# A change to a kernel

A Trainium2 kernel in raw Bass. Each change is traced through the code before it is run; then its result is given, and at the end why.

## The inputs

The reference program's inputs, by name, type and shape:

~~~text
L0_attn_x: float32 [2, 512, 256]
L0_attn_Wq: float32 [2048, 256]
L0_attn_Wk: float32 [2048, 256]
L0_attn_Wv: float32 [2048, 256]
L0_attn_Wo: float32 [256, 2048]
L0_ffn_router_w: float32 [32, 256]
L0_ffn_gate_w: float32 [32, 96, 256]
L0_ffn_up_w: float32 [32, 96, 256]
L0_ffn_down_w: float32 [32, 256, 96]
L1_attn_w_norm: float32 [256]
L1_attn_W_in: float32 [256, 1024]
L1_attn_conv_w: float32 [4, 512]
L1_attn_conv_b: float32 [512]
L1_attn_W_xp: float32 [512, 160]
L1_attn_W_dt: float32 [128, 512]
L1_attn_b_dt: float32 [512]
L1_attn_A_log: float32 [512, 16]
L1_attn_D: float32 [512]
L1_attn_W_out: float32 [512, 256]
L1_ffn_gate_cp: float32 [2033]
L1_ffn_up_cp: float32 [2033]
L1_ffn_down_cp: float32 [2033]
L2_attn_nu_log: float32 [32]
L2_attn_theta_log: float32 [32]
L2_attn_B_re: float32 [32, 256]
L2_attn_B_im: float32 [32, 256]
L2_attn_C_re: float32 [256, 32]
L2_attn_C_im: float32 [256, 32]
L2_attn_D: float32 [256]
L2_ffn_lut: float32 [16]
L2_ffn_gate_idx: int32 [688, 256]
L2_ffn_up_idx: int32 [688, 256]
L2_ffn_down_idx: int32 [256, 688]
L3_attn_w_q: float32 [256, 2048]
L3_attn_b_q: float32 [2048]
L3_attn_w_k: float32 [256, 2048]
L3_attn_b_k: float32 [2048]
L3_attn_w_v: float32 [256, 2048]
L3_attn_b_v: float32 [2048]
L3_attn_w_o: float32 [2048, 256]
L3_attn_b_o: float32 [256]
L3_ffn_router_scale: float32 [256]
L3_ffn_gate_w: float32 [256, 8]
L3_ffn_gate_up: float32 [8, 256, 512]
L3_ffn_down: float32 [8, 256, 256]
L3_ffn_per_expert_scale: float32 [8]
~~~

## The kernel

This version passes the check below. Parts that the changes do not touch are left out, as marked.

~~~python
from contextlib import ExitStack
import numpy as np
import concourse.bass as bass
from concourse import mybir
FP32 = mybir.dt.float32
FP32R = mybir.dt.float32r
BF16 = mybir.dt.bfloat16
INT32 = mybir.dt.int32
ACT = mybir.ActivationFunctionType
ALU = mybir.AluOpType
AXIS = mybir.AxisListType
P = 128
BATCH, T, D = 2, 512, 256
NT = T // P
# ... lines 15 to 23 left out
CH, NS, RANK, TAPS = 512, 16, 128, 4
KC = CH // P
# ... lines 26 to 38 left out
        self.sem = ctx.enter_context(nc.semaphore(name))
        self.base = 0
    def at(self, n):
        return self.base + n
    def close(self, n):
        self.base = self.base + n
class Chain:
    def __init__(self, eng, count, start=0):
        self.eng, self.count, self.start, self.n = eng, count, start, 0
    def link(self, instruction):
        instruction.then_inc(self.count.sem, 1)
        self.n += 1
    def wait(self):
        self.eng.wait_ge(self.count.sem, self.count.at(self.start + self.n))
    def all(self, instruction):
        self.link(instruction)
        self.wait()
class Machine:
    def __init__(self, nc, ctx, dram):
        self.nc, self.ctx, self.dram = nc, ctx, dram
        self.signals = {}
        sb = lambda name, shape, dt=FP32: ctx.enter_context(nc.sbuf_tensor(name, shape, dt))
# ... lines 61 to 67 left out
        self.ident = sb("ident", [P, P])
# ... lines 69 to 80 left out
    def sig(self, name):
        if name not in self.signals:
            self.signals[name] = Signal(self.nc, self.ctx, name)
        return self.signals[name]
# ... lines 85 to 95 left out
def reciprocal_root(nc, chain, rs):
# ... lines 97 to 99 left out
    chain.all(nc.vector.tensor_scalar(rs[:, 4], rs[:, 4], -0.5, 1.5, ALU.mult, ALU.add))
    chain.all(nc.vector.tensor_tensor(rs[:, 3], rs[:, 2], rs[:, 4], ALU.mult))
def prepare(m):
    nc, dram = m.nc, m.dram
    with ExitStack() as local_ctx:
        sb = m.local(local_ctx)
# ... lines 106 to 115 left out
        constants = [
            (m.ident[:], dram["ident"]), (m.ident_bf[:], dram["ident_bf"]), (m.mask_bf[:], dram["mask_bf"]),
            (m.bo_row[:, 0, :], dram["bo"]), (m.bo_row[:, 1, :], dram["bo"]),
            (lru_in[:], dram["lru_in"]), (lru_sign[:], dram["lru_sign"]), (lru_fold[:], dram["lru_fold"]),
        ]
        with nc.Block() as block:
            @block.sync
            def _(sp):
                for dst, src in constants:
                    sp.dma_start(dst, src).then_inc(loaded.sem, 16)
            @block.scalar
            def _(act):
                act.wait_ge(loaded.sem, loaded.at(16 * len(constants)))
                chain = Chain(act, act_chain)
                chain.all(nc.scalar.activation(lru[:, 0:1], lru_in[:, 0:1], ACT.Abs))
                chain.all(nc.scalar.activation(lru[:, 1:2], lru[:, 0:1], ACT.Exp, scale=-1.0))
                nc.scalar.activation(lru[:, 3:4], lru_in[:, 1:2], ACT.Exp).then_inc(lru_act.sem, 1)
                chain.all(nc.scalar.activation(lru[:, 2:3], lru[:, 1:2], ACT.Ln, bias=1.0))
                act.wait_ge(lru_dve.sem, lru_dve.at(1))
                chain.all(nc.scalar.activation(lru[:, 5:6], lru[:, 4:5], ACT.Identity, bias=lru[:, 2:3]))
                chain.all(nc.scalar.activation(lru[:, 6:7], lru[:, 5:6], ACT.Exp))
                nc.scalar.activation(lru[:, 7:8], lru[:, 6:7], ACT.Exp, scale=-1.0).then_inc(lru_act.sem, 1)
                act.wait_ge(lru_dve.sem, lru_dve.at(2))
                nc.scalar.activation(lru[:, 14:15], lru[:, 12:13], ACT.Sin)
                nc.scalar.activation(lru[:, 15:16], lru[:, 13:14], ACT.Sin).then_inc(lru_act.sem, 1)
                act.wait_ge(lru_dve.sem, lru_dve.at(3))
                nc.scalar.activation(m.lru_gamma[:], lru[:, 17:18], ACT.Sqrt)
                act_chain.close(chain.n)
            @block.vector
            def _(dve):
# ... lines 146 to 157 left out
                chain.all(nc.vector.scalar_tensor_tensor(lru[:, 9:10], lru[:, 8:9], -c1, lru[:, 3:4], ALU.mult, ALU.add))
                chain.all(nc.vector.scalar_tensor_tensor(lru[:, 10:11], lru[:, 8:9], -c2, lru[:, 9:10], ALU.mult, ALU.add))
                chain.all(nc.vector.scalar_tensor_tensor(lru[:, 11:12], lru[:, 8:9], -c3, lru[:, 10:11], ALU.mult, ALU.add))
                fold_turn(nc, chain, lru, 11, 16, 18)
                chain.all(nc.vector.tensor_scalar(lru[:, 19:20], lru[:, 16:17], float(np.pi / 2), None, ALU.add))
# ... lines 163 to 169 left out
                chain.all(nc.vector.tensor_scalar(lru[:, 22:23], lru[:, 21:22], -1.0, 1.0, ALU.mult, ALU.add))
# ... lines 171 to 180 left out
                for c in range(2):
# ... lines 182 to 184 left out
                    chain.all(nc.vector.tensor_tensor(blend[:, 2 + c], blend[:, 0], blend[:, 1], ALU.add))
# ... lines 186 to 192 left out
class SplineRows:
    def __init__(self, m, ctx):
        sb = m.local(ctx)
# ... lines 196 to 203 left out
    def make(self, pool, interlude):
        m, nc = self.m, self.m.nc
        load = lambda n: pool.dma_start(self.coef[:, n % 2], m.dram["spline_coef"][n])\
            .then_inc(self.coef_loaded[n % 2].sem, 16)
        pool.dma_start(self.points[:], m.dram["spline_points"]).then_inc(self.loaded.sem, 16)
# ... lines 209 to 212 left out
        for n in range(8):
            pool.wait_ge(self.coef_loaded[n % 2].sem, self.coef_loaded[n % 2].at(16 * (n // 2 + 1)))
            rows = self.rows[:, n]
            for j in range(WINDOW):
                for w in range(3):
                    out = self.term[:, j % 2, w] if j else rows[:, w]
                    chain.link(nc.gpsimd.tensor_scalar(out, self.coef[:, n % 2, j], self.points[:, n, w, j:j + 1],
                                                       1.0, ALU.mult, ALU.mult))
                chain.wait()
                if j == WINDOW // 2:
                    interlude(2 * n)
                if j:
                    chain.link(nc.gpsimd.tensor_tensor(rows, rows, self.term[:, j % 2], ALU.add))
            chain.wait()
# ... lines 227 to 233 left out
    def turn(self):
        m, nc = self.m, self.m.nc
        turned, stored = m.sig("rows_turned"), m.sig("turned_stored")
        with nc.Block() as block:
            @block.tensor
            def _(pe):
                for n in range(8):
                    if n >= 2:
                        pe.wait_ge(stored.sem, stored.at(n - 1))
                    for w in range(3):
                        for k in range(KD):
                            at = ((w % 2) * 2 + k) * P
                            last = nc.tensor.transpose(m.banks[:, 2 * (n % 2) + w // 2, at:at + P],
                                                       self.rows[:, n, w, k * P:(k + 1) * P], m.ident[:])
                    last.then_inc(turned.sem, 1)
            @block.scalar
            def _(act):
                for n in range(8):
                    act.wait_ge(turned.sem, turned.at(n + 1))
                    half, q = divmod(n, 4)
                    b = 2 * (n % 2)
                    for w in range(2):
                        out = m.spline_gu[:, :, w, half * 512:(half + 1) * 512]
                        out = out.rearrange("p k (c q) -> p k q c", q=4)[:, :, q, :]
                        src = m.banks[:, b, w * 2 * P:(w + 1) * 2 * P].rearrange("p (k c) -> p k c", k=KD)
                        nc.scalar.activation(out, src, ACT.Copy)
                    src = m.banks[:, b + 1, 0:2 * P].rearrange("p (k c) -> p k c", k=KD)
                    nc.scalar.activation(m.spline_down[:, 2 * q:2 * q + 2, half * P:(half + 1) * P], src, ACT.Copy)\
                      .then_inc(stored.sem, 1)
        turned.close(8)
        stored.close(8)
class TableWeights:
    LINKS = 4 + LUT // 2 + 7 + 1
    def __init__(self, m, ctx):
        sb = m.local(ctx)
# ... lines 269 to 273 left out
        self.carrier = sb("carrier", [P, 3])
# ... lines 275 to 277 left out
    def load(self, sp, g, par):
        src = self.m.dram["lut_idx"][bass.ds(g, 1)].rearrange("a p f -> (a p) f")
        sp.dma_start(self.idx[:, par], src).then_inc(self.idx_loaded[par].sem, 16)
    def start(self, sp):
        sp.dma_start(self.table[:], self.m.dram["lut"].broadcast_to([P, LUT])).then_inc(self.loaded.sem, 16)
# ... lines 283 to 286 left out
    def part(self, dve, g, par, pair, quarter):
        nc, chain = self.m.nc, Chain(dve, self.chain, self.LINKS * g)
        carry = lambda n: nc.vector.memset(self.carrier[:, n:n + 1], 0.0)
# ... lines 290 to 292 left out
        if quarter == 0:
            dve.wait_ge(self.idx_loaded[par].sem, self.idx_loaded[par].at(16 * (pair + 1)))
            for b in range(4):
                ins = nc.vector.tensor_scalar(bits[:, b], self.idx[:, par], 1 << b, None, ALU.bitwise_and)
                chain.link(ins)
        if quarter == 1:
            chain.wait()
            dve.sem_inc(self.read.sem, 1)
            for j in range(LUT // 2):
                chain.link(nc.vector.tensor_scalar(tree[:, j], bits[:, 0], self.delta[:, j:j + 1],
                                                   self.table[:, 2 * j:2 * j + 1], ALU.mult, ALU.add))
        if quarter == 2:
            chain.wait()
            carry(0)
            for a in (0, 2, 4, 6):
                chain.link(nc.vector.copy_predicated(tree[:, a], bits[:, 1], tree[:, a + 1]))
        if quarter == 3:
            chain.wait()
            carry(1)
            for a in (0, 4):
                chain.link(nc.vector.copy_predicated(tree[:, a], bits[:, 2], tree[:, a + 2]))
            chain.wait()
            carry(2)
            chain.link(nc.vector.copy_predicated(tree[:, 0], bits[:, 3], tree[:, 4]))
            chain.wait()
            chain.link(nc.vector.tensor_copy(self.m.lut_w[:, bass.ds(g * LUT_CHUNK, LUT_CHUNK)], tree[:, 0]))
    def close(self):
        self.loaded.close(17)
        self.chain.close(GROUPS * self.LINKS)
        self.read.close(GROUPS)
        for s in self.idx_loaded:
            s.close(16 * GROUPS // 2)
def fold_turn(nc, chain, v, src, dst, tmp):
    chain.all(nc.vector.tensor_scalar(v[:, tmp:tmp + 1], v[:, src:src + 1], float(np.pi), -TWO_PI,
                                      ALU.is_gt, ALU.mult))
    chain.all(nc.vector.tensor_tensor(v[:, dst:dst + 1], v[:, src:src + 1], v[:, tmp:tmp + 1], ALU.add))
    chain.all(nc.vector.tensor_scalar(v[:, tmp:tmp + 1], v[:, dst:dst + 1], -float(np.pi), TWO_PI,
                                      ALU.is_lt, ALU.mult))
    chain.all(nc.vector.tensor_tensor(v[:, dst:dst + 1], v[:, dst:dst + 1], v[:, tmp:tmp + 1], ALU.add))
def normalise(m, b, layer):
# ... lines 333 to 336 left out
    with ExitStack() as local_ctx:
        sb = m.local(local_ctx)
        extra = sb("extra", [P, NT, D])
        skip = sb("skip", [P, D])
        with nc.Block() as block:
            @block.sync
            def _(sp):
                if layer == 0:
                    sp.dma_start(m.x[:], m.dram["x"][b].rearrange("(t p) d -> p t d", p=P)).then_inc(loaded.sem, 16)
                if layer == 3:
                    sp.dma_start(skip[:], m.dram["lru_d"].broadcast_to([P, D])).then_inc(loaded.sem, 16)
            @block.vector
            def _(dve):
# ... lines 350 to 352 left out
                if layer:
                    for h in range(2):
                        x_pair = m.x[:, 2 * h:2 * h + 2].rearrange("p t d -> p (t d)")
                        chain.link(nc.vector.tensor_tensor(x_pair, x_pair, m.acc[:, h, :], ALU.add))
                    if layer == 2:
                        chain.wait()
                        chain.link(nc.vector.tensor_tensor(m.x[:], m.x[:], m.xn[:], ALU.add))
                    if layer == 3:
                        chain.link(nc.vector.tensor_tensor(extra[:], m.xn[:],
                                                           skip[:].unsqueeze(1).broadcast_to([P, NT, D]), ALU.mult))
                        chain.wait()
                        chain.link(nc.vector.tensor_tensor(m.x[:], m.x[:], extra[:], ALU.add))
                    chain.wait()
                for t in range(NT):
                    chain.link(nc.vector.bn_stats(m.stats[:, t], m.x[:, t]))
                chain.wait()
                for t in range(NT):
                    chain.link(nc.vector.bn_aggr(m.mv[:, t], m.stats[:, t]))
                chain.wait()
                nc.vector.tensor_scalar(m.rs[:, 0], m.mv[:, :, 1], 1e-5, None, ALU.add).then_inc(stepped.sem, 1)
# ... lines 373 to 384 left out
            @block.scalar
            def _(act):
                act.wait_ge(stepped.sem, stepped.at(1))
                nc.scalar.activation(m.rs[:, 1], m.rs[:, 0], ACT.Sqrt).then_inc(rooted.sem, 1)
                for k in range(KD):
                    act.wait_ge(turned.sem, turned.at(k + 1))
                    nc.scalar.activation(m.xnT[:, k], m.banks[:, k, :], ACT.Copy)
                    nc.scalar.activation(m.xnT_parts[0][:, k], m.banks[:, k, :], ACT.Copy)\
                      .then_inc(high_ready.sem, 1)
            @block.tensor
            def _(pe):
                for k in range(KD):
                    for t in range(NT):
                        pe.wait_ge(normed.sem, normed.at(t + 1))
                        last = nc.tensor.transpose(m.banks[:, k, t * P:(t + 1) * P],
                                                   m.xn[:, t, k * P:(k + 1) * P], m.ident[:])
                    last.then_inc(turned.sem, 1)
# ... lines 402 to 409 left out
def attention(m, layer, spline=None):
    nc = m.nc
    rotary = layer == 0
    heads_dram = m.dram[f"heads{layer}"]
# ... lines 414 to 424 left out
    with ExitStack() as local_ctx:
        sb = m.local(local_ctx)
# ... lines 427 to 446 left out
        bias_of = lambda h, which: biases[:, bass.ds(h, 1), which:which + 1].rearrange("p a n -> p (a n)")
# ... lines 448 to 455 left out
        with nc.Block() as block:
            @block.sync
            def _(sp):
                def load(h, par):
                    sp.dma_start(raw[par][:], head_rows(heads_dram, h)).then_inc(loaded[par].sem, 16)
                load(0, 0)
                if rotary:
                    sp.dma_start(rope_cos[:], m.dram["rope_cos"]).then_inc(rope_loaded.sem, 16)
                    sp.dma_start(rope_sin[:], m.dram["rope_sin"]).then_inc(rope_loaded.sem, 16)
                else:
                    sp.dma_start(biases[:], m.dram["biases3"]).then_inc(rope_loaded.sem, 16)
                load(1, 1)
                with sp.Fori(0, HEADS // 2 - 1) as i:
                    for par in range(2):
                        h = 2 * i + par
                        sp.wait_ge(qkv_split.sem, qkv_split.at(h + 1))
                        sp.wait_ge(wo_split.sem, wo_split.at(h + 1))
                        load(h + 2, par)
            @block.tensor
            def _(pe):
# ... lines 476 to 506 left out
                def turn():
                    for k in range(NT):
                        out = score_tile(3 - k)
                        for i in range(k, NT):
                            last = nc.tensor.transpose(out[:, (i - k) * P:(i - k + 1) * P],
                                                       prob_tile(i)[:, k * P:(k + 1) * P], m.ident[:])
# ... lines 513 to 568 left out
                with pe.Fori(0, HEADS // 2 - 1) as i:
# ... lines 570 to 576 left out
            @block.vector
            def _(dve):
                def spread_qk(h, par, at):
                    if not rotary:
                        for which in range(2):
                            dve.wait_ge(qk_high.sem, qk_high.at(2 * h + which + 1))
                            last = nc.vector.scalar_tensor_tensor(
                                qkT_low[:, which], qk_psum[:, which], bias_of(h, which),
                                qkT[:, which].bitcast(FP32), ALU.add, ALU.subtract)
# ... lines 586 to 594 left out
                    chain.link(nc.vector.tensor_tensor(rot[0:32, 0], qk_psum[32:64], sin(32), ALU.mult))
                    chain.link(nc.vector.tensor_tensor(rot[32:64, 0], qk_psum[0:32], sin(0), ALU.mult))
                    cos = rope_cos[:].unsqueeze(1).broadcast_to([64, 2, T])
                    chain.link(nc.vector.tensor_tensor(rot[:, 1], qk_psum[0:64], cos, ALU.mult))
                    chain.wait()
                    nc.vector.tensor_tensor(qkT[0:64], rot[:, 0], rot[:, 1], ALU.add).then_inc(qk_ready.sem, 1)
                def softmax(h, at):
                    chain = Chain(dve, dve_chain, at)
                    for n, i in enumerate((3, 2, 1, 0)):
                        if n < 3:
                            dve.wait_ge(scored.sem, scored.at(3 * h + n + 1))
                        chain.link(nc.vector.reduce_max(row_max[:, i:i + 1], score_tile(i), AXIS.X))
                    chain.wait()
# ... lines 608 to 615 left out
                def store_low(h):
# ... lines 617 to 626 left out
                    else:
                        last = nc.vector.scalar_tensor_tensor(yT_low[:], v_psum, bias_of(h, 2), yT[:].bitcast(FP32),
                                                              ALU.add, ALU.subtract)
# ... lines 630 to 633 left out
                with dve.Fori(0, HEADS // 2 - 1) as i:
# ... lines 635 to 645 left out
            @block.scalar
            def _(act):
# ... lines 648 to 697 left out
                with act.Fori(0, HEADS // 2 - 1) as i:
# ... lines 699 to 704 left out
            @block.gpsimd
            def _(pool):
                def low(columns, high, split, h, par):
                    pool.wait_ge(high.sem, high.at(h + 1))
                    nc.gpsimd.tensor_tensor(parts[par][1][:, columns], raw[par][:, columns],
                                            parts[par][0][:, columns].bitcast(FP32), ALU.subtract)                      .then_inc(split.sem, 1)
                low_qkv = lambda h, par: low(slice(0, QKV), qkv_high, qkv_split, h, par)
                low_wo = lambda h, par: low(slice(QKV, QKV + D), wo_high, wo_split, h, par)
                def lows(h, par):
                    low_qkv(h + 2, par)
                    low_wo(h + 1, 1 - par)
                low_qkv(0, 0)
                low_wo(0, 0)
                low_qkv(1, 1)
                if spline:
                    spline.make(pool, lambda h: lows(h, h % 2) if h < HEADS - 2 else None)
                else:
                    with pool.Fori(0, HEADS // 2 - 1) as i:
                        for par in range(2):
                            lows(2 * i + par, par)
                low_wo(HEADS - 1, 1)
# ... lines 726 to 742 left out
def head_rows(dram, h):
    return dram[bass.ds(h, 1)].rearrange("a p f -> (a p) f")
# ... lines 745 to 748 left out
def gated_mlp_engines(m, shape, sb, first_bank, gate_up, down, scale_of, split):
# ... lines 750 to 752 left out
    F, R = shape.cols, len(shape.rows)
# ... lines 754 to 789 left out
    def turn(pe, n, par):
        pe.wait_ge(hidden_ready.sem, hidden_ready.at(n + 1))
        for r, rows in enumerate(shape.rows):
            last = nc.tensor.transpose(turned_psum(par)[0:rows, r], hidden[par][:, r * P:r * P + rows], m.ident[:])
        last.then_inc(hidden_turned.sem, 1)
    def add(pe, n, t, par, gpar):
# ... lines 796 to 838 left out
    def close():
        n = NT * shape.groups
        for s in (gate_done, gated, hidden_ready, hidden_turned, hiddenT_ready, added):
            s.close(n)
        if split:
            low_ready.close(n)
    m.store_low = store_low
    return multiply, turn, add, activate, store_turned, gate, close, gate_done, added
def mixture(m, layer, with_table=False):
# ... lines 848 to 850 left out
    F, R = shape.cols, len(shape.rows)
    experts_dram, router_dram = m.dram[f"experts{layer}"], m.dram[f"router{layer}"]
# ... lines 853 to 862 left out
    with ExitStack() as local_ctx:
        sb = m.local(local_ctx)
# ... lines 865 to 878 left out
        scale_of = lambda g, t, e: weight[:, t, bass.ds(g * shape.experts + e, 1)]
        multiply, turn, add, activate, store_turned, gate, close, gate_done, added = gated_mlp_engines(
# ... lines 881 to 886 left out
        with nc.Block() as block:
            @block.sync
            def _(sp):
                def load(g, gpar):
                    sp.dma_start(raw[gpar][:], head_rows(experts_dram, g)).then_inc(experts_loaded[gpar].sem, 16)
                sp.dma_start(router[:], router_dram).then_inc(loaded.sem, 16)
                if layer == 3:
                    sp.dma_start(router_scale[:], m.dram["router_scale"]).then_inc(loaded.sem, 16)
                    sp.dma_start(per_expert[:], m.dram["per_expert"].broadcast_to([P, E])).then_inc(loaded.sem, 16)
                if table:
                    table.start(sp)
                for g in range(2):
                    load(g, g)
                    if table:
                        table.load(sp, g, g)
                with sp.Fori(0, GROUPS // 2 - 1) as i:
                    for gpar in range(2):
                        g = 2 * i + gpar
                        sp.wait_ge(gu_split.sem, gu_split.at(g + 1))
                        sp.wait_ge(down_split.sem, down_split.at(g + 1))
                        load(g + 2, gpar)
                        if table:
                            sp.wait_ge(table.read.sem, table.read.at(g + 1))
                            table.load(sp, g + 2, gpar)
            @block.tensor
            def _(pe):
# ... lines 913 to 921 left out
                def step(n, c, pair):
# ... lines 923 to 929 left out
                    if not (isinstance(n, int) and n == 0):
# ... lines 931 to 933 left out
                        add(pe, n - 1, prev % NT, prev % 2, prev // NT)
# ... lines 935 to 937 left out
                with pe.Fori(0, GROUPS // 2 - 1) as i:
# ... lines 939 to 942 left out
                add(pe, ITEMS - 1, NT - 1, 1, 1)
            @block.vector
            def _(dve):
                chain = Chain(dve, dve_chain)
                chain.link(nc.vector.memset(logits[:, :, E:], -3e38))
                dve.wait_ge(loaded.sem, loaded.at(16 * n_loads))
                if layer == 3:
# ... lines 950 to 954 left out
                    nc.vector.tensor_scalar(m.rs[:, 0], square_sum[:], 1.0 / D, 1e-6, ALU.mult, ALU.add)\
# ... lines 956 to 965 left out
                for t in range(NT):
                    chain.link(nc.vector.max(top[:, t], logits[:, t]))
                chain.wait()
                chain.link(nc.vector.tensor_tensor(expd[:], logits[:, :, 0:E],
                                                   top[:, :, 0:1].broadcast_to([P, NT, E]), ALU.subtract))
                chain.wait()
                chain.all(nc.vector.memset(top[:, :, TOP:], -3e38))
                for t in range(NT):
                    chain.link(nc.vector.match_replace(replaced[:, t], top[:, t], logits[:, t], 3e38))
                chain.wait()
# ... lines 976 to 1002 left out
                with dve.Fori(0, GROUPS // 2 - 1) as i:
# ... lines 1004 to 1008 left out
            @block.scalar
            def _(act):
# ... lines 1011 to 1054 left out
                with act.Fori(0, GROUPS // 2 - 1) as i:
# ... lines 1056 to 1059 left out
            @block.gpsimd
            def _(pool):
                def low(columns, high, split, g, gpar):
                    pool.wait_ge(high.sem, high.at(g + 1))
                    nc.gpsimd.tensor_tensor(parts[gpar][1][:, columns], raw[gpar][:, columns],
                                            parts[gpar][0][:, columns].bitcast(FP32), ALU.subtract)\
                      .then_inc(split.sem, 1)
                low_gu = lambda g, gpar: low(slice(0, GU), gu_high, gu_split, g, gpar)
                low_down = lambda g, gpar: low(slice(GU, GU + R * D), down_high, down_split, g, gpar)
                low_gu(0, 0)
                low_down(0, 0)
                low_gu(1, 1)
                with pool.Fori(0, GROUPS // 2 - 1) as i:
                    low_down(2 * i + 1, 1)
                    low_gu(2 * i + 2, 0)
                    low_down(2 * i + 2, 0)
                    low_gu(2 * i + 3, 1)
                low_down(GROUPS - 1, 1)
# ... lines 1078 to 1092 left out
def state_space(m):
    nc, dram = m.nc, m.dram
    loaded, in_weights = m.sig("ss_loaded"), m.sig("ss_in_loaded")
    square_step, stepped, rooted = m.sig("square_step"), m.sig("ln_var"), m.sig("ln_root")
    scaled, turned, xmT_ready = m.sig("ln_normed"), m.sig("ln_turned"), m.sig("xmT_ready")
    projected, xs_ready, z_ready = m.sig("ss_projected"), m.sig("xs_ready"), m.sig("z_ready")
    conv_ready, u_ready = m.sig("conv_ready"), m.sig("u_ready")
    low_rank, dt_in, bc_split = m.sig("low_rank"), m.sig("dt_in"), m.sig("bc_split")
    spread, b_stored, c_stored = m.sig("bc_spread"), m.sig("b_stored"), m.sig("c_stored")
    dt_done, dt_parts = m.sig("dt_done"), m.sig("dt_parts")
    softplus_step, delta_ready = m.sig("softplus_step"), m.sig("delta_ready")
    decay_ready, scanned, product_ready, summed = (m.sig("decay_ready"), m.sig("scanned"), m.sig("product_ready"),
                                                   m.sig("summed"))
# ... lines 1106 to 1122 stand in the diff
        w_norm, A = sb("w_norm", [P, KD]), sb("A", [P, KC, NS])
# ... lines 1124 to 1132 stand in the diff
            m, shape, sb, 0, lambda g, k: m.spline_gu[:, k, :, bass.ds(g * D, D)],
            lambda g, r: m.spline_down[:, bass.ds(2 * g + r, 1), :].rearrange("p a d -> p (a d)"), None, False)
# ... lines 1135 to 1141 stand in the diff
            @block.sync
            def _(sp):
                sp.dma_start(w_in, dram["w_in"]).then_inc(in_weights.sem, 16)
                for dst, src in loads:
                    sp.dma_start(dst, src).then_inc(loaded.sem, 16)
            @block.tensor
            def _(pe):
                for k in range(KD):
                    for t in range(NT):
                        pe.wait_ge(scaled.sem, scaled.at(t + 1))
                        last = nc.tensor.transpose(m.banks[:, k, t * P:(t + 1) * P], xm[:, t, k * P:(k + 1) * P],
                                                   m.ident[:])
# ... lines 1154 to 1156 left out
                for c in range(2 * KC):
                    if c >= 2:
                        if c - 2 < KC:
                            pe.wait_ge(xs_ready.sem, xs_ready.at(c - 1))
                        else:
                            pe.wait_ge(z_ready.sem, z_ready.at(c - 1 - KC))
                    for k in range(KD):
                        last = nc.tensor.matmul(m.banks[:, 4 + c % 2, :], w_in[:, k, c * P:(c + 1) * P], xmT[:, k],
                                                start=k == 0, stop=k == KD - 1)
                    last.then_inc(projected.sem, 1)
                pe.wait_ge(loaded.sem, loaded.at(16 * len(loads)))
                for k in range(KC):
                    pe.wait_ge(u_ready.sem, u_ready.at(k + 1))
                    nc.tensor.matmul(m.banks[:, 0, :], w_xp[:, k, 0:RANK], u[:, k], start=k == 0, stop=k == KC - 1)
                    last = nc.tensor.matmul(m.banks[0:2 * NS, 1, :], w_xp[:, k, RANK:], u[:, k],
                                            start=k == 0, stop=k == KC - 1)
                last.then_inc(low_rank.sem, 1)
                pe.wait_ge(dt_in.sem, dt_in.at(1))
                pe.wait_ge(z_ready.sem, z_ready.at(KC))
                for c in range(KC):
                    if c >= 2:
                        pe.wait_ge(dt_parts.sem, dt_parts.at(c - 1))
                    nc.tensor.matmul(m.banks[:, 4 + c % 2, :], w_dt[:, c * P:(c + 1) * P], rank_in[:],
                                     start=True, stop=True).then_inc(dt_done.sem, 1)
                pe.wait_ge(bc_split.sem, bc_split.at(1))
                for n in range(NS):
                    for which, stored in ((0, b_stored), (1, c_stored)):
                        if n >= 2:
                            pe.wait_ge(stored.sem, stored.at(n - 1))
                        nc.tensor.matmul(m.banks[:, 2 * which + n % 2, :], select[:, which * NS + n, :], split[:],
                                         start=True, stop=True).then_inc(spread.sem, 1)
                pe.wait_ge(b_stored.sem, b_stored.at(NS))
                pe.wait_ge(c_stored.sem, c_stored.at(NS))
                pe.wait_ge(dt_parts.sem, dt_parts.at(KC))
                pe.sem_inc(summed.sem, PRODUCTS)
                with pe.Fori(0, KC) as c:
                    pe.wait_ge(y_taken.sem, y_taken.at(c + 1))
                    for n in range(NS):
                        pe.wait_ge(product_ready.sem, product_ready.at(NS * c + n + 1))
# ... lines 1196 to 1209 stand in the diff
                        last = nc.tensor.matmul(m.acc_tile(t), yg[:, t * P:(t + 1) * P],
                                                w_out[:, bass.ds(c, 1), :].rearrange("p a d -> p (a d)"),
                                                start=False, stop=False, skip_group_check=True)
                    last.then_inc(joined.sem, 1)
            @block.scalar
            def _(act):
                for t in range(NT):
                    nc.scalar.activation(squares, m.xn[:, t], ACT.Square, accum_out=square_sum[:, t:t + 1])\
                      .then_inc(square_step.sem, 1)
                    act.wait_ge(square_step.sem, square_step.at(t + 1))
                act.wait_ge(stepped.sem, stepped.at(1))
                nc.scalar.activation(m.rs[:, 1], m.rs[:, 0], ACT.Sqrt).then_inc(rooted.sem, 1)
                act.wait_ge(loaded.sem, loaded.at(16 * len(loads)))
                for k in range(KD):
                    act.wait_ge(turned.sem, turned.at(k + 1))
                    nc.scalar.activation(xmT[:, k], m.banks[:, k, :], ACT.Copy, scale=w_norm[:, k:k + 1])\
                      .then_inc(xmT_ready.sem, 1)
                for c in range(KC):
                    act.wait_ge(projected.sem, projected.at(c + 1))
                    nc.scalar.activation(xp[:, c, TAPS - 1:], m.banks[:, 4 + c % 2, :], ACT.Copy)\
                      .then_inc(xs_ready.sem, 1)
                for c in range(KC):
                    act.wait_ge(projected.sem, projected.at(KC + c + 1))
                    nc.scalar.activation(silu_z[:, c], m.banks[:, 4 + c % 2, :], ACT.Silu).then_inc(z_ready.sem, 1)
                for c in range(KC):
# ... lines 1235 to 1237 left out
                nc.scalar.activation(rank_in[:], m.banks[:, 0, :], ACT.Copy).then_inc(dt_in.sem, 1)
                for c in range(KC):
# ... lines 1240 to 1243 left out
                act.wait_ge(dt_parts.sem, dt_parts.at(KC))
                nc.scalar.activation(du, du, ACT.Exp, scale=-1.0).then_inc(softplus_step.sem, 1)
                nc.scalar.activation(A[:], A[:], ACT.Exp).then_inc(softplus_step.sem, 1)
                act.wait_ge(softplus_step.sem, softplus_step.at(2))
                nc.scalar.activation(du, du, ACT.Ln, bias=1.0).then_inc(softplus_step.sem, 1)
                for n in range(NS):
                    act.wait_ge(spread.sem, spread.at(2 * n + 1))
                    nc.scalar.activation(Bs[:, n], m.banks[:, n % 2, :], ACT.Copy).then_inc(b_stored.sem, 1)
                act.wait_ge(delta_ready.sem, delta_ready.at(1))
                with act.Fori(0, KC) as c:
                    for n in range(NS):
                        act.wait_ge(scanned.sem, scanned.at(NS * c + n + 1))
                        nc.scalar.activation(decay[:, n % DECAYS],
# ... lines 1257 to 1269 stand in the diff
                chain = Chain(dve, dve_chain)
                dve.wait_ge(square_step.sem, square_step.at(NT))
                nc.vector.tensor_scalar(m.rs[:, 0], square_sum[:], 1.0 / D, 1e-5, ALU.mult, ALU.add)\
                  .then_inc(stepped.sem, 1)
                dve.wait_ge(stepped.sem, stepped.at(1))
                dve.wait_ge(rooted.sem, rooted.at(1))
                reciprocal_root(nc, chain, m.rs)
                for t in range(NT):
                    nc.vector.tensor_scalar(xm[:, t], m.xn[:, t], m.rs[:, 3, t:t + 1], None, ALU.mult)\
                      .then_inc(scaled.sem, 1)
                dve.wait_ge(loaded.sem, loaded.at(16 * len(loads)))
                chain.all(nc.vector.memset(xp[:, :, 0:TAPS - 1], 0.0))
                conv = delta
                for c in range(KC):
                    dve.wait_ge(xs_ready.sem, xs_ready.at(c + 1))
                    chain.all(nc.vector.tensor_scalar(conv[:, c], xp[:, c, 0:T], vec[:, c, 0:1], vec[:, c, 4:5],
                                                      ALU.mult, ALU.add))
                    for j in range(1, TAPS):
                        last = nc.vector.scalar_tensor_tensor(conv[:, c], xp[:, c, j:j + T], vec[:, c, j:j + 1],
                                                              conv[:, c], ALU.mult, ALU.add)
# ... lines 1290 to 1293 left out
                bc = m.banks[0:2 * NS, 1, :]
                chain.all(nc.vector.tensor_copy(split[0:2 * NS], bc))
                chain.all(nc.vector.tensor_tensor(rest, bc, split[0:2 * NS], ALU.subtract))
                chain.all(nc.vector.tensor_copy(mid[:], rest))
                chain.link(nc.vector.tensor_copy(split[2 * NS:4 * NS], mid[:]))
                chain.link(nc.vector.tensor_tensor(split[4 * NS:6 * NS], rest, mid[:], ALU.subtract))
                chain.wait()
                nc.vector.memset(rest[:, 0:1], 0.0).then_inc(bc_split.sem, 1)
                dve.wait_ge(softplus_step.sem, softplus_step.at(3))
                chain.link(nc.vector.tensor_scalar(A[:], A[:], -1.0, None, ALU.mult))
                chain.all(nc.vector.tensor_tensor(delta[:], delta[:], du, ALU.add))
                chain.all(nc.vector.tensor_tensor(du, delta[:], u[:], ALU.mult))
                nc.vector.memset(rest[:, 0:1], 0.0).then_inc(delta_ready.sem, 1)
                for n in range(NS):
                    dve.wait_ge(spread.sem, spread.at(2 * n + 2))
                    nc.vector.tensor_copy(Cs[:, n], m.banks[:, 2 + n % 2, :]).then_inc(c_stored.sem, 1)
                dve.wait_ge(c_stored.sem, c_stored.at(NS))
                dve.wait_ge(b_stored.sem, b_stored.at(NS))
                dve.sem_inc(scanned.sem, DECAYS)
                dve.sem_inc(y_taken.sem, 1)
                ahead = chain.n
                with dve.Fori(0, KC) as c:
# ... lines 1316 to 1336 stand in the diff
                            nc.vector.scalar_tensor_tensor(hidden[t % 2][:], blended[t % 2][:], 0.5,
# ... lines 1338 to 1348 stand in the diff
                     (z_ready, KC), (conv_ready, KC), (u_ready, KC), (low_rank, 1), (dt_in, 1), (bc_split, 1),
                     (spread, 2 * NS), (b_stored, NS), (c_stored, NS), (dt_done, KC), (dt_parts, KC),
                     (softplus_step, 3), (delta_ready, 1), (decay_ready, KC * NS), (scanned, KC * NS + DECAYS),
                     (product_ready, KC * NS), (summed, KC * NS + PRODUCTS), (y_taken, KC + 1), (gated_y, KC),
                     (joined, KC)):
            s.close(n)
def clear_acc(m, pe):
    for h in range(2):
        m.nc.tensor.matmul(m.acc[:, h, :], m.one_row[:], m.zero_row[:], start=True, stop=False,
                           skip_group_check=True)
def linear_recurrence(m):
    nc, dram = m.nc, m.dram
# ... lines 1361 to 1365 left out
    with ExitStack() as local_ctx:
        sb = m.local(local_ctx)
# ... lines 1368 to 1371 left out
        multiply, turn, add, activate, store_turned, gate, close, gate_done, _ = gated_mlp_engines(
# ... lines 1373 to 1375 left out
        with nc.Block() as block:
            @block.sync
            def _(sp):
                sp.dma_start(w_b[:], dram["lru_b"]).then_inc(loaded.sem, 16)
                sp.dma_start(w_c[:], dram["lru_c"]).then_inc(loaded.sem, 16)
            @block.tensor
            def _(pe):
                clear_acc(m, pe)
                pe.wait_ge(loaded.sem, loaded.at(32))
                for k in range(KD):
                    last = nc.tensor.matmul(lru_psum, w_b[:, k], m.xnT[:, k], start=k == 0, stop=k == KD - 1)
                last.then_inc(projected.sem, 1)
                for s in range(STEPS):
                    pe.wait_ge(h_ready.sem, h_ready.at(s + 1))
                    shift = 1 << s
                    nc.tensor.matmul(lru_psum[:, shift:], m.lru_step[:, s], h[:, 0:T - shift], start=True, stop=True)\
                      .then_inc(stepped.sem, 1)
                pe.wait_ge(h_ready.sem, h_ready.at(STEPS + 1))
                for t in range(NT):
                    nc.tensor.matmul(m.acc_tile(t), h[:, t * P:(t + 1) * P], w_c[:], start=False, stop=False,
                                     skip_group_check=True)
                multiply(0, 0, 0)
                for n in range(ITEMS):
                    if n + 1 < ITEMS:
                        multiply((n + 1) % NT, (n + 1) % 2, (n + 1) // NT)
                    turn(pe, n, n % 2)
                    if n:
                        add(pe, n - 1, (n - 1) % NT, (n - 1) % 2, (n - 1) // NT)
                add(pe, ITEMS - 1, NT - 1, 1, 1)
            @block.vector
            def _(dve):
                dve.wait_ge(loaded.sem, loaded.at(32))
                dve.wait_ge(projected.sem, projected.at(1))
                nc.vector.tensor_scalar(w_c[STATES:], w_c[STATES:], -1.0, None, ALU.mult)
                nc.vector.tensor_scalar(h[:], lru_psum, m.lru_gamma[:], None, ALU.mult).then_inc(h_ready.sem, 1)
                for s in range(STEPS):
                    dve.wait_ge(h_ready.sem, h_ready.at(s + 1))
                    dve.wait_ge(stepped.sem, stepped.at(s + 1))
                    shift = 1 << s
                    nc.vector.tensor_tensor(h[:, shift:], h[:, shift:], lru_psum[:, shift:], ALU.add)\
                      .then_inc(h_ready.sem, 1)
                for n in range(ITEMS):
                    gate(dve, n, None, n % NT, n % 2)
            @block.scalar
            def _(act):
                for n in range(ITEMS):
                    activate(act, n, n % 2)
                    if n:
                        store_turned(act, n - 1, (n - 1) % 2)
                store_turned(act, ITEMS - 1, 1)
# ... lines 1426 to 1429 left out
def finish(m, b, out, add_mixer=True):
    nc = m.nc
    joined, stored = m.sig("sequence_joined"), m.sig("sequence_stored")
    with nc.Block() as block:
        @block.vector
        def _(dve):
            for h in range(2):
                x_pair = m.x[:, 2 * h:2 * h + 2].rearrange("p t d -> p (t d)")
                nc.vector.tensor_tensor(x_pair, x_pair, m.acc[:, h, :], ALU.add).then_inc(joined.sem, 1)
        @block.sync
        def _(sp):
            for h in range(2):
                sp.wait_ge(joined.sem, joined.at(h + 1))
                sp.dma_start(out[b, h * 2 * P:(h + 1) * 2 * P].rearrange("(t p) d -> p t d", p=P),
                             m.x[:, 2 * h:2 * h + 2]).then_inc(stored.sem, 16)
            sp.wait_ge(stored.sem, stored.at(32))
    joined.close(2)
    stored.close(32)
def clear_stage(m):
    with m.nc.Block() as block:
        @block.tensor
        def _(pe):
            clear_acc(m, pe)
STOP = 4
def hybrid_stack_kernel(nc, dram, out):
    with ExitStack() as ctx:
        m = Machine(nc, ctx, dram)
# ... lines 1457 to 1477 left out
def shape_constants():
    f32, bf16 = np.float32, np.dtype("bfloat16")
    out = {"ident": np.eye(P, dtype=f32), "ident_bf": np.eye(P).astype(bf16)}
# ... lines 1481 to 1487 left out
    rows = np.arange(6 * NS)[:, None, None] % (2 * NS) == np.arange(2 * NS)[None, :, None]
    out["select"] = np.broadcast_to(rows, (6 * NS, 2 * NS, P)).astype(bf16)
# ... lines 1490 to 1493 left out
    base, frac, at = spline_grid()
# ... lines 1495 to 1510 left out
    at = i - 1 - base[:, None]
# ... lines 1512 to 1518 left out
def laid_out(v):
# ... lines 1520 to 1548 left out
    out["w_xp"] = by_rows(v["L1_attn_W_xp"])
    out["w_dt"] = v["L1_attn_W_dt"]
    out["w_out"] = by_rows(v["L1_attn_W_out"])
    vec = np.concatenate([v["L1_attn_conv_w"], v["L1_attn_conv_b"][None], v["L1_attn_b_dt"][None],
                          v["L1_attn_D"][None]])
    out["ss_vec"] = np.ascontiguousarray(vec.reshape(7, KC, P).transpose(2, 1, 0))
    out["a_log"] = by_rows(v["L1_attn_A_log"])
    base, _, _ = spline_grid()
# ... lines 1557 to 1572 left out
def kernel(**inputs):
# ... lines 1574 to 1579 left out
    dram = {name[3:]: nc.dram_tensor(name, a.shape, mybir.dt.from_np(a.dtype), kind="ExternalInput").ap()
            for name, a in arrays.items()}
    out = nc.dram_tensor("out", (BATCH, T, D), FP32, kind="ExternalOutput").ap()
    hybrid_stack_kernel(nc, dram, out)
    result = run_bass_kernel_spmd(nc, [arrays], core_ids=[0])
    return result.results[0]["out"]
~~~

## The check

Each version is built for the chip and then run in the instruction-level simulator with its race detector on. The run must end, and the outputs must be finite and agree with the reference within bounds. A version can fail by a data race, a semaphore race, a deadlock, NaN or inf, wrong values, a read of memory that it has not written, or a refusal by the build. The simulator fills memory that was never written with NaN and refuses most reads of bytes that still belong to an earlier tile.

## Change 1, to the kernel above

~~~diff
--- before.py
+++ after.py
@@ -1106,17 +1106,21 @@
     y_taken, gated_y, joined = m.sig("y_taken"), m.sig("gated_y"), m.sig("joined")
     dve_chain = m.sig("dve_chain")
     shape = Hidden(KC, D, (P, P), 1, ACT.Tanh)
-    DECAYS, PRODUCTS = 2, 4
-    CHAIN_TILE = NS + NT
+    DECAYS, INFLOWS, PRODUCTS = 4, 4, 2
+    MULTIPLY, GATE, TURN, ADD = (0, 3, 6, 9), (3, 6, 9, 12), (4, 7, 10, 13), (6, 9, 12, 15)
+    TANH, STORE = (5, 8, 11, 14), (8, 11, 14, 15)
+    CHAIN_TILE = NT
+    inflow_ready = m.sig("inflow_ready")
     with ExitStack() as local_ctx:
         sb = m.local(local_ctx)
         xp = sb("xp", [P, KC, T + TAPS - 1])
         u, silu_z, delta = sb("u", [P, KC, T]), sb("silu_z", [P, KC, T]), sb("delta", [P, KC, T])
         Bs, Cs = sb("Bs", [P, NS, T]), sb("Cs", [P, NS, T])
-        decay, inflow = sb("decay", [P, DECAYS, T]), sb("inflow", [P, 2, T])
-        state, product = sb("state", [P, 2, T]), sb("product", [P, PRODUCTS, T])
-        yg = sb("yg", [P, T])
-        w_xp, w_dt, w_out = sb("w_xp", [P, KC, RANK + 2 * NS]), sb("w_dt", [P, CH]), sb("w_out", [P, KC, D])
+        rings = sb("rings", [P, DECAYS + INFLOWS + PRODUCTS, T])
+        decay, inflow, product = rings[:, 0:DECAYS], rings[:, DECAYS:DECAYS + INFLOWS], rings[:, DECAYS + INFLOWS:]
+        state = sb("state", [P, 2, T])
+        yg, carrier = sb("yg", [P, T]), sb("carrier", [P, 2])
+        w_out = sb("w_out", [P, KC, D])
         split = sb("split", [3 * 2 * NS, T], BF16)
         mid = sb("mid", [2 * NS, T], BF16)
         vec = sb("vec", [P, KC, 7])
@@ -1124,9 +1128,11 @@
         square_sum = sb("square_sum", [P, NT])
         blended = [sb(f"blended{i}", [P, D]) for i in range(2)]
         xm = decay[:, 0:2].rearrange("p a t -> p (a t)").rearrange("p (t d) -> p t d", t=NT)
-        xmT, rank_in = inflow, yg
+        xmT, rank_in = decay[:, 2:4], yg
+        w_xp = product.rearrange("p a t -> p (a t)")[:, 0:KC * (RANK + 2 * NS)]
+        w_xp, w_dt = w_xp.rearrange("p (k c) -> p k c", k=KC), Bs[:, NS - 1]
         squares, rest = state[:, 0, 0:D], state[0:2 * NS, 1]
-        select = product[0:6 * NS].rearrange("p a t -> p (a t)").bitcast(BF16).rearrange("p (r c) -> p r c", c=P)
+        select = inflow[0:6 * NS].rearrange("p a t -> p (a t)").bitcast(BF16).rearrange("p (r c) -> p r c", c=P)
         w_in = Cs[:, NS - 4:].rearrange("p a t -> p (a t)").rearrange("p (k c) -> p k c", k=KD)
         du = xp[:, :, 0:T]
         multiply, turn, add, activate, store_turned, _, close, gate_done, _ = gated_mlp_engines(
@@ -1135,7 +1141,7 @@
         gated, hidden_ready = m.sig("gated"), m.sig("hidden_ready")
         act_out, hidden = m.last_mlp
         y_psum = m.banks[:, 4, :]
-        loads = [(w_xp[:], dram["w_xp"]), (w_dt[:], dram["w_dt"]), (w_out[:], dram["w_out"]),
+        loads = [(w_xp, dram["w_xp"]), (w_dt, dram["w_dt"]), (w_out[:], dram["w_out"]),
                  (select, dram["select"]), (vec[:], dram["ss_vec"]), (w_norm[:], dram["w_norm"]),
                  (A[:], dram["a_log"])]
         with nc.Block() as block:
@@ -1196,14 +1202,14 @@
                         nc.tensor.matmul(y_psum, m.ident[:], product[:, n % PRODUCTS], start=n == 0, stop=n == NS - 1)\
                           .then_inc(summed.sem, 1)
                         item = NT * c
-                        if n in (0, 2, 6, 10):
-                            t = (0, 2, 6, 10).index(n)
+                        if n in MULTIPLY:
+                            t = MULTIPLY.index(n)
                             multiply(t, t % 2, c)
-                        if n in (3, 7, 11, 13):
-                            t = (3, 7, 11, 13).index(n)
+                        if n in TURN:
+                            t = TURN.index(n)
                             turn(pe, item + t, t % 2)
-                        if n in (5, 9, 12, 14):
-                            t = (5, 9, 12, 14).index(n)
+                        if n in ADD:
+                            t = ADD.index(n)
                             add(pe, item + t, t, t % 2, c)
                     pe.wait_ge(gated_y.sem, gated_y.at(c + 1))
                     for t in range(NT):
@@ -1257,13 +1263,13 @@
                                              delta[:, bass.ds(c, 1), :].rearrange("p a t -> p (a t)"), ACT.Exp,
                                              scale=A[:, bass.ds(c, 1), n:n + 1].rearrange("p a n -> p (a n)"))\
                           .then_inc(decay_ready.sem, 1)
-                        if n in (1, 3, 7, 11):
-                            t = (1, 3, 7, 11).index(n)
+                        if n in TANH:
+                            t = TANH.index(n)
                             act.wait_ge(gate_done.sem, gate_done.at(NT * c + t + 1))
                             nc.scalar.activation(act_out[t % 2][:], m.banks[:, t % 2, 0:D], ACT.Tanh, scale=0.5)\
                               .then_inc(gated.sem, 1)
-                        if n in (4, 8, 12, 14):
-                            t = (4, 8, 12, 14).index(n)
+                        if n in STORE:
+                            t = STORE.index(n)
                             store_turned(act, NT * c + t, t % 2)
             @block.vector
             def _(dve):
@@ -1316,21 +1322,17 @@
                     tile = Chain(dve, dve_chain, ahead + CHAIN_TILE * c)
                     row = lambda a: a[:, bass.ds(c, 1), :].rearrange("p a t -> p (a t)")
                     scalar = lambda j: vec[:, bass.ds(c, 1), j:j + 1].rearrange("p a n -> p (a n)")
-                    du_c = xp[:, bass.ds(c, 1), 0:T].rearrange("p a t -> p (a t)")
-                    tile.link(nc.vector.tensor_tensor(inflow[:, 0], du_c, Bs[:, 0], ALU.mult))
                     for n in range(NS):
-                        tile.wait()
+                        dve.wait_ge(inflow_ready.sem, inflow_ready.at(NS * c + n + 1))
                         dve.wait_ge(decay_ready.sem, decay_ready.at(NS * c + n + 1))
-                        nc.vector.tensor_tensor_scan(state[:, n % 2], decay[:, n % DECAYS], inflow[:, n % 2], 0.0,
+                        nc.vector.tensor_tensor_scan(state[:, n % 2], decay[:, n % DECAYS], inflow[:, n % INFLOWS], 0.0,
                                                      ALU.mult, ALU.add).then_inc(scanned.sem, 1)
-                        if n + 1 < NS:
-                            tile.link(nc.vector.tensor_tensor(inflow[:, (n + 1) % 2], du_c, Bs[:, n + 1], ALU.mult))
                         dve.wait_ge(scanned.sem, scanned.at(NS * c + n + 1 + DECAYS))
                         dve.wait_ge(summed.sem, summed.at(NS * c + n + 1))
                         nc.vector.tensor_tensor(product[:, n % PRODUCTS], state[:, n % 2], Cs[:, n], ALU.mult)\
                           .then_inc(product_ready.sem, 1)
-                        if n in (2, 4, 8, 12):
-                            t = (2, 4, 8, 12).index(n)
+                        if n in GATE:
+                            t = GATE.index(n)
                             dve.wait_ge(gated.sem, gated.at(NT * c + t + 1))
                             tile.all(nc.vector.scalar_tensor_tensor(blended[t % 2][:], act_out[t % 2][:], 1.0,
                                                                     m.banks[:, t % 2, D:2 * D], ALU.add, ALU.mult))
@@ -1338,11 +1340,25 @@
                                                            m.banks[:, t % 2, 0:D], ALU.mult, ALU.mult)\
                               .then_inc(hidden_ready.sem, 1)
                     dve.wait_ge(summed.sem, summed.at(NS * c + NS + PRODUCTS))
-                    nc.vector.scalar_tensor_tensor(state[:, 0], row(u), scalar(6), y_psum, ALU.mult, ALU.add)\
+                    nc.vector.scalar_tensor_tensor(yg[:], row(u), scalar(6), y_psum, ALU.mult, ALU.add)\
                       .then_inc(y_taken.sem, 1)
                     dve.wait_ge(y_taken.sem, y_taken.at(c + 2))
-                    nc.vector.tensor_tensor(yg[:], state[:, 0], row(silu_z), ALU.mult).then_inc(gated_y.sem, 1)
+                    nc.vector.tensor_tensor(yg[:], yg[:], row(silu_z), ALU.mult).then_inc(gated_y.sem, 1)
                 dve_chain.close(ahead + KC * CHAIN_TILE)
+            @block.gpsimd
+            def _(pool):
+                nc.gpsimd.memset(carrier[:], 0.0)
+                pool.wait_ge(delta_ready.sem, delta_ready.at(1))
+                pool.wait_ge(b_stored.sem, b_stored.at(NS))
+                pool.wait_ge(c_stored.sem, c_stored.at(NS))
+                with pool.Fori(0, KC) as c:
+                    for n in range(NS):
+                        pool.wait_ge(scanned.sem, scanned.at(NS * c + n + 1))
+                        nc.gpsimd.tensor_tensor(carrier[:, 0:1], carrier[:, 1:2], carrier[:, 1:2], ALU.mult)
+                        nc.gpsimd.tensor_tensor(inflow[:, n % INFLOWS],
+                                                xp[:, bass.ds(c, 1), 0:T].rearrange("p a t -> p (a t)"),
+                                                Bs[:, n], ALU.mult).then_inc(inflow_ready.sem, 1)
+        inflow_ready.close(KC * NS)
         close()
         for s, n in ((in_weights, 16), (loaded, 16 * len(loads)), (square_step, NT), (stepped, 1), (rooted, 1),
                      (scaled, NT), (turned, KD), (xmT_ready, KD), (projected, 2 * KC), (xs_ready, KC),
~~~

### Trace

1. The diff, hunk by hunk.
- Hunk 1: `DECAYS` 2 to 4, `PRODUCTS` 4 to 2, new `INFLOWS` = 4, new step tuples, `CHAIN_TILE = NT`, new signal `inflow_ready`. `decay`, `inflow` and `product` become rows 0-3, 4-7 and 8-9 of `rings`. `carrier` [128, 2] is new; `w_xp` and `w_dt` lose their tensors.
- Hunk 2: `xmT` moves to `decay[:, 2:4]`, `w_xp` onto `product`, `w_dt` onto `Bs[:, 15]`, `select` onto `inflow`.
- Hunk 3: `loads` uses the new views.
- Hunks 4 and 5: TensorE uses `MULTIPLY`, `TURN`, `ADD`; ScalarE uses `TANH`, `STORE`.
- Hunk 6: VectorE loses the inflow multiply and its `tile.wait()`, waits on `inflow_ready`, and gates at `GATE`.
- Hunk 7: the y sum goes into `yg`. A GpSimd block computes `inflow`.

2. Shapes and space. `w_xp` needs 4 × 160 = 640 of the 1024 floats in `product`. `w_dt` is 512 floats, one row of `Bs`. `select` needs 32 × 128 bf16 = 8192 bytes, which is four `inflow` rows. `rings` takes 20480 bytes against 16384 before, and 2560 + 2048 bytes are freed, so space shrinks. The GpSimd operands are all in SBUF, which is legal.

3. Aliases: does a new writer overtake an old reader?
- `Bs[:, 15]` is written after `spread.at(31)`; those matmuls follow the `w_dt` matmuls, and the Trainium skill, "PSUM — Partial Sum Buffer", states that matmuls complete in program order.
- `product` is written after `summed.at(1)`, raised by `pe.sem_inc` behind `b_stored.at(NS)`, long after the `w_xp` matmuls.
- `inflow` over `select`: GpSimd waits for `b_stored.at(NS)` and `c_stored.at(NS)`, and the last C copy waited for `spread.at(32)`.
- `decay` over `xmT`: ScalarE waited for `projected.at(8)` before its loop.
All four are ordered.

4. Rings. `scanned` starts at 4. The GpSimd wait `scanned.at(16c + n + 1)` passes at once for m = 16c + n = 0 to 3. For m = 4 it needs 5, which is scan 0, the reader of slot 0. For m = 63 it needs 64, scan 59, slot 3. `product`: `summed` starts at 2, product 2 needs 3, which is matmul 0. `inflow_ready` reaches 64, as closed. The tile chain keeps four `tile.all` links per c, matching `CHAIN_TILE` = 4.

5. Is there a cycle in the main pipeline at n? TensorE step n needs product n. Product n needs scan n, which needs decay n and inflow n. ScalarE issues decay n once scan n − 4 is done. VectorE places gate t after product `GATE[t]`, behind `dve.wait_ge(gated.sem, gated.at(NT * c + t + 1))`. The tanh that raises `gated` sits on ScalarE after decay `TANH[t]`.

6. First trip, c = 0, t = 0. VectorE finishes scan 3 and product 3, so `scanned` = 8, then waits for `gated.at(1)`. ScalarE must pass decay 5, which needs `scanned.at(6)`; 8 meets it. The tanh needs `gate_done.at(1)`, from `multiply` at TensorE step 0, which needs only product 0. Gate 0 runs. For t = 1: VectorE stops after step 6 with `scanned` = 11; the tanh follows decay 8, which needs 9, and `multiply` 1 stands at TensorE step 3. For t = 3: VectorE stops after step 12 with 17; decay 14 needs 15. No cycle through `gated`.

7. Turn, store and add. `turn` 0 at TensorE step 4 waits for `hidden_ready.at(1)` from gate 0 at VectorE step 3. Store 0 follows ScalarE decay 8, which needs `scanned.at(9)`, scan 4. Add 0 stands at TensorE step 6, and by its name needs store 0. On ScalarE at n = 8 the order is decay 8, tanh 1, store 0; tanh 1 needs `multiply` 1 from step 3, already issued, and store 0 needs turn 0 from step 4. At TensorE step 6 `multiply` 2 precedes add 0 and reuses bank 0, which gate 0 released at VectorE step 3. Last: store 2 at n = 14 would feed add 2 at TensorE step 12; decay 14 needs scan 10, tanh 3 needs `multiply` 3 from step 9. Store 3 at n = 15 needs turn 3 at step 13, then add 3 at step 15. The bodies of `multiply`, `add` and `store_turned` are left out; the printed waits show no cycle.

8. Buffer reuse by parity. `act_out[0]` is rewritten by tanh 2, which waits for `multiply` 2 at TensorE step 6, after turn 0 waited for gate 0. `hidden[0]` is rewritten by gate 2 after product 9, which waited for matmul 7, later than turn 0. Both orders hold.

9. `yg`. The sum into `yg` for c + 1 waits for `summed.at(16(c+1) + 18)`, matmuls that follow the `yg` readers of c. The in-place multiply waits for `y_taken.at(c + 2)`, raised by the sum. `state[:, 0]` is now read by product 14 and rewritten by scan 0 of the next c, with the `summed` wait between them. Within a trip, scan n + 2 overwrites `state` after product n + 1 waited for `summed.at(16c + n + 2)`, which is matmul n − 1, not matmul n. So product n has no direct completion wait on VectorE. Indirect orders fail too: decay n + 2 and inflow n + 2 need only scan n − 2. Before the change, `tile.wait()` waited on an inflow multiply issued after product n, the link of step n + 1, whose completion on that queue covered it. Now product n + 1 waits for `scanned` at scan n + 1, which was issued after product n, and that wait precedes scan n + 2. So the same cover exists, and the suspicion closes on that line.

10. `carrier`. `nc.gpsimd.memset(carrier[:], 0.0)` carries no `then_inc`. The first `tensor_tensor(carrier[:, 0:1], carrier[:, 1:2], carrier[:, 1:2], ...)` reads column 1 and writes column 0. Between them stand waits on `delta_ready`, `b_stored`, `c_stored` and `scanned`, all raised by other engines that never waited for the memset. No semaphore therefore orders this read after the write. The memset is the first GpSimd instruction of the block, so no completed later GpSimd instruction covers it either; the first `inflow_ready` increment comes after the read. The Trainium skill, "GPSIMD Engine Reference", states that completion gates only what waits on the instruction's semaphore and does not hold back the next Pool instruction. It warns chiefly of reads across cores, and here each core reads its own partitions, which leaves some doubt. Other GpSimd code in the kernel, `SplineRows.make`, puts `chain.wait()` before a same-partition read of `term`. Later trips also rewrite column 0 with no wait on the previous write; m = 0 to 3 follow each other unguarded.

11. Weighing. Aliases, counts and rings close, and no deadlock shows in printed lines, though hidden waits in the MLP helpers leave one possible. The unguarded read of `carrier` after its memset is present on every schedule and is met at c = 0, n = 0, before the retimed pipeline runs. The forecast is a data race on `carrier`, unless the detector accepts GpSimd program order on the same partitions.

Verdict before the run: it fails with a data race (chance of passing: 36 in 100).

### Result

The version failed with a data race.

~~~text
RaceCondition: Single-core race (core 0)
READ(carrier_8) without proper synchronization with prior op WRITE(carrier_8) which is Pool instruction #247, but this READ is only synchronized with Pool instructions through #246.
Prior Instruction I-3613 :  PL Memset out=[dt.float32@carrier_8_set:[[2, 128], [1, 2]]] mode=Const constant=0 
Current Instruction I-3627 :  PL TensorTensor wait:S[scanned]>=R[Pool_tmp_3624] out=[dt.float32@carrier_8_set:[[2, 128], [1, 1]]] in=[dt.float32@carrier_8_set+1:[[2, 128], [1, 1]], dt.float32@carrier_8_set+1:[[2, 128], [1, 1]]] op=AluOpType.mult 
~~~

## Trying a fix

Step 10 found it: Memset I-3613 is Pool instruction #247, and I-3627's read is covered only through #246. The repair drops that read. Step 10's unguarded rewrites of column 0 need mending too; four columns let the `scanned` wait cover each reuse.

~~~diff
--- before.py
+++ after.py
@@ -1120,5 +1120,5 @@
         decay, inflow, product = rings[:, 0:DECAYS], rings[:, DECAYS:DECAYS + INFLOWS], rings[:, DECAYS + INFLOWS:]
         state = sb("state", [P, 2, T])
-        yg, carrier = sb("yg", [P, T]), sb("carrier", [P, 2])
+        yg, carrier = sb("yg", [P, T]), sb("carrier", [P, INFLOWS])
         w_out = sb("w_out", [P, KC, D])
         split = sb("split", [3 * 2 * NS, T], BF16)
@@ -1348,5 +1348,4 @@
             @block.gpsimd
             def _(pool):
-                nc.gpsimd.memset(carrier[:], 0.0)
                 pool.wait_ge(delta_ready.sem, delta_ready.at(1))
                 pool.wait_ge(b_stored.sem, b_stored.at(NS))
@@ -1355,5 +1354,5 @@
                     for n in range(NS):
                         pool.wait_ge(scanned.sem, scanned.at(NS * c + n + 1))
-                        nc.gpsimd.tensor_tensor(carrier[:, 0:1], carrier[:, 1:2], carrier[:, 1:2], ALU.mult)
+                        nc.gpsimd.memset(carrier[:, n % INFLOWS:n % INFLOWS + 1], 0.0)
                         nc.gpsimd.tensor_tensor(inflow[:, n % INFLOWS],
                                                 xp[:, bass.ds(c, 1), 0:T].rearrange("p a t -> p (a t)"),
~~~

Nothing reads `carrier` now. Write m reuses the column of m - 4 after `scanned.at(m + 1)`; that is scan m - 4, which waited for the inflow multiply issued behind the older write. No count changes, and the tensor grows by only 8 bytes per partition. The main risk is a second fault later in the retimed pipeline, where helper bodies are left out; the printed orders of steps 3 to 9 hold. Chance of passing: 79 in 100.

The patched version passed the check.

The pass confirms that the patched version has no race on `carrier` and no second fault in the simulator; it was not run on a chip. It cures the fault: the racing read is gone, and no wait was added. It gives up the two-input multiply in favour of a `memset`; the inflow multiply stays on GpSimd. The widening to `INFLOWS` columns was not tested alone, so its need is not proven.

## Why change 1 failed

The deciding rule comes from the message: a read after a write on the same GpSimd queue needs proper synchronization, such as a wait or an explicit drain, and program order is not enough. Before the change `state_space` had no GpSimd block and no `carrier`, so no such pair existed.

The message is stricter than the cross-core warning that step 10 cites. No instruction uses the value in column 0, so a stale read could not reach an output and only the checker objects.

The trace in hindsight. Step 10 decided it and holds: it named the writer, the reader and the waits that do not cover them. The result settles the doubt of steps 10 and 11: the detector does not accept GpSimd program order on the same partitions. The rewrites of column 0 that step 10 also named were not reported, and no run tested them alone. Step 7 rested on the left-out bodies of `multiply`, `add` and `store_turned`; the patched version changes only `carrier` lines and passed, so no deadlock arose there in the simulator.

To carry over. When a change makes one GpSimd or VectorE instruction read what an earlier one on the same queue wrote, check that a wait on a semaphore that depends on the writer's completion, or an explicit drain, stands between them. Waits on other engines' signals that never waited for the writer do not order the pair.
